# A change to a kernel

A Trainium2 kernel in Tile for eight cores. Each change is traced through the code before it is run; then its result is given, and at the end why.

## The inputs

From the reference program:

~~~python
kernel_name = 'mk_cond_seq_d2_seqx_r4_c5be8f'
~~~

The reference program's inputs, by name, type and shape, before any split over the cores:

~~~text
x: bfloat16 [64, 64, 256]
cond_256: bfloat16 [64, 64]
L0_cond_norm_w: bfloat16 [256, 64]
L0_cond_up_w: bfloat16 [2048, 256]
L0_cond_down_w: bfloat16 [256, 1024]
L1_cond_Wd: bfloat16 [128, 256]
L1_cond_bd: bfloat16 [128]
L1_cond_Wu: bfloat16 [256, 128]
L1_cond_bu: bfloat16 [256]
L1_cond_Wdd: bfloat16 [32768, 64]
L1_cond_bdd: bfloat16 [32768]
L1_cond_Wdu: bfloat16 [32768, 64]
L1_cond_bdu: bfloat16 [32768]
~~~

## The kernel

This version passes the check below. Lines that stand in the diff are not repeated here, as marked.

~~~python
import concourse.bass as bass
import concourse.tile as tile
from concourse import mybir
from concourse.masks import make_identity
AF = mybir.ActivationFunctionType
ALU = mybir.AluOpType
AX = mybir.AxisListType
BF = mybir.dt.bfloat16
F16 = mybir.dt.float16
F32 = mybir.dt.float32
ALL = ("core_a", "core_b", "hbm")
GROUPS = [list(range(8))]
# ... lines 13 to 19 stand in the diff
        "L1_cond_Wdd": (ALL, None),
        "L1_cond_bdd": (ALL,),
        "L1_cond_Wdu": (ALL, None),
        "L1_cond_bdu": (ALL,),
    }
def kernel(tc: tile.TileContext, ins: dict, outs: list) -> None:
    nc = tc.nc
    x = ins["x"]
    cond = ins["cond_256"]
    norm_w = ins["L0_cond_norm_w"]
    up_w = ins["L0_cond_up_w"]
    down_w = ins["L0_cond_down_w"]
    Wd, bd = ins["L1_cond_Wd"], ins["L1_cond_bd"]
    Wu, bu = ins["L1_cond_Wu"], ins["L1_cond_bu"]
    Wdd, bdd = ins["L1_cond_Wdd"], ins["L1_cond_bdd"]
    Wdu, bdu = ins["L1_cond_Wdu"], ins["L1_cond_bdu"]
    out = outs[0]
    E = mybir.EngineType
    with (
        tc.sbuf_pool(name="const", bufs=1) as cp,
        tc.sbuf_pool(name="work", bufs=2) as wp,
# ... lines 41 to 61 stand in the diff
        wu_n = cp.tile([32, 128], BF, name="wu_n")
        bdu_n = cp.tile([32, 128], BF, name="bdu_n")
        bd_sb = cp.tile([128, 1], BF, name="bd_sb")
        bu_sb = cp.tile([128, 256], BF, name="bu_sb")
# ... lines 66 to 98 stand in the diff
                cc.wait_inc(cc.sems[i], 16, acquire=[dst[:]])
# ... lines 100 to 139 stand in the diff
                    for t in range(2):
# ... lines 141 to 266 stand in the diff
                x1v = x1s[t][:].rearrange("q (p t) -> q t p", t=2)
# ... lines 268 to 274 stand in the diff
                    bb = t * 2 + b
                    for dt in range(2):
                        nc.tensor.matmul(
# ... lines 278 to 302 stand in the diff
            sw = cp.tile([128, 1], F32, name="sw")
            nc.vector.reciprocal(out=sw[:], in_=mw[:])
            tq = cp.tile([128, 256], BF, name="tq")
            nc.vector.tensor_scalar(out=tq[:], in0=dnT[:], scalar1=sw[:], scalar2=192.0, op0=ALU.mult, op1=ALU.add)
# ... lines 307 to 362 stand in the diff
~~~

## The check

Each version is built for the chip and then run in the instruction-level simulator with its race detector on. The run must end, and the outputs must be finite and agree with the reference within bounds. A version can fail by a data race, a semaphore race, a deadlock, NaN or inf, wrong values, a read of memory that it has not written, or a refusal by the build. The simulator fills memory that was never written with NaN and refuses most reads of bytes that still belong to an earlier tile. Tile gives a tile its slot at its first write; tiles of one tag take their slots in the order in which the code first writes them, while other ready work may be reordered; a deadlock over slots is found when the kernel is built. The race detector takes semaphore waits and drains, with what follows from them, as order. Queue order serves between TensorE's matmuls and transposes, except in the row-tile case below; on another engine it does not order a compute instruction's write after an earlier compute instruction's read, whatever the distance. It also counts as data races, when nothing orders them, two engines on one PSUM bank and 32-partition quadrant, reads included; two matmuls from different row tiles of one tiling mode into one bank and quadrant; and two Pool instructions in which different Q7 cores both read or both write the same 16 partitions, the cores being counted from each operand's start partition. A wait on an engine's compute instruction covers its earlier compute instructions. Most reads of SBUF or PSUM bytes last written under another tensor's name are refused, padding included.

## Change 1, to the kernel above

~~~diff
--- before.py
+++ after.py
@@ -13,7 +13,6 @@
 def input_shard_spec():
     return {
         "x": (ALL, None, None),
-        "L0_cond_up_w": (ALL, None),
         "L0_cond_down_w": (None, ALL),
         "L1_cond_Wd": (ALL, None),
         "L1_cond_Wu": (ALL, None),
@@ -41,21 +40,21 @@
         tc.psum_pool(name="ps", bufs=2) as pp,
         tc.manual_schedule(engines={E.PE, E.Activation, E.DVE, E.Pool, E.SP}),
     ):
-        upS = [cp.tile([128, 129], F32, name="upS0"), cp.tile([128, 128], F32, name="upS1")]
-        upT = [cp.tile([128, 8, 129], F32, name="upT0"), cp.tile([128, 8, 128], F32, name="upT1")]
+        asum = cp.tile([128, 1], F32, name="asum")
+        asums = cp.tile([128, 8, 1], F32, name="asums")
         dnS = cp.tile([128, 256], BF, name="dnS")
         wdT = cp.tile([128, 8, 256], BF, name="wdT")
         gsrc = [cp.tile([128, 8, 256], BF, name=f"gsrc{w}") for w in range(2)]
         grecv = [cp.tile([128, 8, 256], BF, name=f"grecv{w}") for w in range(2)]
         fin = [cp.tile([128, 256], BF, name=f"fin{t}") for t in range(4)]
         every = [cp.tile([128, 8, 256], BF, name=f"every{t}") for t in range(4)]
-        up_sb = cp.tile([128, 2, 256], BF, name="up_sb")
+        up_sb = [[cp.tile([128, 4, 256], BF, name=f"up_sb{hf}{g}") for g in range(2)] for hf in range(2)]
+        upT = [[cp.tile([128, 2, 512], BF, name=f"upT{hf}{g}") for g in range(2)] for hf in range(2)]
         dn_sb = cp.tile([128, 2, 128], BF, name="dn_sb")
         cond2 = cp.tile([64, 2, 64], BF, name="cond2")
         wdd = cp.tile([128, 32, 64], BF, name="wdd")
         x_sb = cp.tile([128, 4, 256], BF, name="x_sb")
         nw = cp.tile([128, 2, 64], BF, name="nw")
-        cown = cp.tile([8, 2, 64], BF, name="cown")
         wdu = cp.tile([128, 32, 64], BF, name="wdu")
         wd_n = cp.tile([16, 256], BF, name="wd_n")
         bdd_n = cp.tile([16, 256], BF, name="bdd_n")
@@ -66,33 +65,35 @@
         idb = cp.tile([128, 128], BF, name="idb")
         idf = cp.tile([128, 128], F32, name="idf")
         idh = cp.tile([128, 128], F16, name="idh")
-        BD = cp.tile([128, 2, 64], BF, name="BD")
-        BDo = cp.tile([128, 2, 8], BF, name="BDo")
+        cTs = cp.tile([128, 64], BF, name="cTs")
+        cTu = cp.tile([128, 64], BF, name="cTu")
         ones = cp.tile([128, 128], F32, name="ones")
         mhalf = cp.tile([128, 4], F32, name="mhalf")
         warm = cp.tile([128, 8], F32, name="warm")
         wz = cp.tile([128, 512], BF, name="wz")
-        dTp = [cp.tile([128, 2, 128], BF, name=f"dTp{i}") for i in range(2)]
         nc.vector.memset(warm[:], 0.0)
         nc.vector.memset(wz[:], 0.0)
-        nc.scalar.activation(out=warm[:], in_=warm[:], func=AF.Gelu)
-        nc.sync.dma_start(out=up_sb[:], in_=up_w[:, :].rearrange("(j p) d -> p j d", p=128))
-        nc.scalar.dma_start(out=dn_sb[:], in_=down_w[:, :].rearrange("(t p) f -> p t f", p=128))
-        nc.sync.dma_start(out=wdd[:], in_=Wdd[:, :].rearrange("(p j) h -> p j h", j=32))
+        nc.vector.memset(ones[:], 1.0)
+        def up_load(hf, g):
+            r0 = (1024 if g == 0 else 0) + hf * 512
+            nc.sync.dma_start(out=up_sb[hf][g][:], in_=up_w[r0:r0 + 512, :].rearrange("(j p) d -> p j d", p=128))
+        up_load(0, 0)
         nc.scalar.dma_start(out=cond2[:], in_=cond[:, :].rearrange("b (o h) -> b o h", o=1).broadcast_to([64, 2, 64]))
         nc.sync.dma_start(out=x_sb[:], in_=x[:, :, :].rearrange("b s d -> (b s) d").rearrange("(t p) d -> p t d", p=128))
         nc.scalar.dma_start(out=nw[:], in_=norm_w[:, :].rearrange("(t p) h -> p t h", p=128))
-        pid = nc.scalar.partition_id()
-        nc.scalar.dma_start(out=cown[:], in_=cond[bass.ds(pid * 8, 8), :].rearrange("b (o h) -> b o h", o=1).broadcast_to([8, 2, 64]))
-        for tl in (BD, BDo):
-            nc.vector.memset(tl[:], 0.0)
-        nc.vector.memset(ones[:], 1.0)
+        nc.scalar.activation(out=warm[:], in_=warm[:], func=AF.Gelu)
+        up_load(0, 1)
+        nc.sync.dma_start(out=dn_sb[:], in_=down_w[:, :].rearrange("(t p) f -> p t f", p=128))
+        up_load(1, 0)
+        up_load(1, 1)
+        nc.sync.dma_start(out=wdd[:], in_=Wdd[:, :].rearrange("(p j) h -> p j h", j=32))
+        pid = nc.vector.partition_id()
         wps = pp.tile([128, 512], F32, name="wps", tag="gp")
-        for i in range(6):
+        for i in range(5):
             nc.tensor.matmul(wps[:], lhsT=wz[:, 0:128], rhs=wz[:], start=True, stop=True)
         with tc.collective(
-            replica_groups=GROUPS, sems=9,
-            shared_outs=[upT[0][:], upT[1][:], wdT[:], grecv[0][:], grecv[1][:]] + [e[:] for e in every],
+            replica_groups=GROUPS, sems=8,
+            shared_outs=[asums[:], wdT[:], grecv[0][:], grecv[1][:]] + [e[:] for e in every],
         ) as cc:
             def gather(i, dst, src):
                 cc.remote_dma_broadcast_einops(dst[:], src[:], remote_sem=cc.sems[i], repeat="R p f -> S p R f")
@@ -100,40 +101,46 @@
             make_identity(nc, idb[:])
             nc.gpsimd.dma_start(out=bdd_n[:], in_=bdd[:].rearrange("(n d) -> n d", d=256))
             nc.gpsimd.dma_start(out=wd_n[:], in_=Wd[:, :])
-            nc.gpsimd.memset(mhalf[:], -0.5)
-            nc.vector.tensor_copy(out=idf[:], in_=idb[:])
-            nc.vector.tensor_copy(out=idh[:], in_=idb[:])
-            junk2 = cp.tile([128, 256], BF, name="junk2")
-            asum = cp.tile([128, 1], F32, name="asum")
-            nc.scalar.activation(out=junk2[:], in_=dn_sb[:].rearrange("p t f -> p (t f)"), func=AF.Abs, accum_out=asum[:])
-            nc.scalar.copy(out=upS[0][:, 128:129], in_=asum[:])
-            for j in range(2):
-                tpu = pp.tile([128, 2, 128], BF, name="tpu", tag="tr")
-                for dt in range(2):
-                    nc.tensor.transpose(tpu[:, dt, :], up_sb[:, j, dt * 128:(dt + 1) * 128], idb[:])
-                nc.vector.tensor_copy(out=upS[j][:, 0:128].bitcast(BF), in_=tpu[:].rearrange("p t f -> p (t f)"))
-                gather(j, upT[j], upS[j])
-            nc.vector.memset(wdu[:, 0, 0:2], 0.0)
-            for q in range(2):
-                nc.sync.dma_start(out=wdu[:, q * 16:(q + 1) * 16, :], in_=Wdu[q * 2048:(q + 1) * 2048, :].rearrange("(d p) h -> p d h", p=128))
             nc.gpsimd.dma_start(out=bdu_n[:], in_=bdu[:].rearrange("(d n) -> d n", n=128))
             nc.gpsimd.dma_start(out=wu_n[:], in_=Wu[:, :])
-            for i in range(2):
-                nc.gpsimd.memset(dTp[i][:], 0.0)
-            ctp = pp.tile([128, 64], BF, name="ctp", tag="mm")
-            nc.tensor.transpose(ctp[:], cond2[:].rearrange("b j h -> b (j h)"), idb[:64, :64])
-            nc.vector.tensor_scalar(out=BD[0:64, 0, :], in0=ctp[0:64, :], scalar1=0.1, scalar2=None, op0=ALU.mult)
-            nc.vector.tensor_scalar(out=BD[64:128, 1, :], in0=ctp[64:128, :], scalar1=0.1, scalar2=None, op0=ALU.mult)
-            tpd = pp.tile([128, 256], BF, name="tpd", tag="mm")
-            for dt in range(2):
-                nc.tensor.transpose(tpd[:, dt * 128:(dt + 1) * 128], dn_sb[:, dt, :], idb[:])
-            dnT = cp.tile([128, 256], BF, name="dnT")
-            nc.scalar.copy(out=dnT[:], in_=tpd[:])
+            nc.gpsimd.memset(mhalf[:], -0.5)
+            nc.vector.tensor_copy(out=idh[:], in_=idb[:])
+            nc.vector.tensor_copy(out=idf[:], in_=idb[:])
+            ups = {}
+            def up_t(hf, g):
+                tp = pp.tile([128, 2, 4, 128], BF, name="tpu", tag="tr")
+                for k in range(2):
+                    for j in range(4):
+                        nc.tensor.transpose(tp[:, k, j, :], up_sb[hf][g][:, j, k * 128:(k + 1) * 128], idb[:])
+                ups[hf, g] = tp
+            def up_c(hf, g, eng):
+                o, i_ = upT[hf][g][:], ups[hf, g][:].rearrange("p k j f -> p k (j f)")
+                if eng == "v":
+                    nc.vector.tensor_copy(out=o, in_=i_)
+                else:
+                    nc.scalar.copy(out=o, in_=i_)
+            hT = cp.tile([128, 2, 512], BF, name="hT")
+            sc = cp.tile([128, 2, 8], F32, name="sc")
+            xps = {}
+            def x_t(tt):
+                xp = pp.tile([128, 2, 4, 64], BF, name="xp", tag="vp")
+                for dt in range(2):
+                    for u in range(2):
+                        nc.tensor.transpose(xp[:, dt, 2 * u:2 * u + 2, :].rearrange("p b s -> p (b s)"), x_sb[:, tt * 2 + u, dt * 128:(dt + 1) * 128], idb[:])
+                xps[tt] = xp
+            def x_c(tt):
+                for dt in range(2):
+                    nc.vector.tensor_tensor(
+                        out=hT[:, dt, tt * 256:(tt + 1) * 256].rearrange("p (b s) -> p b s", b=4),
+                        in0=xps[tt][:, dt, :, :],
+                        in1=sc[:, dt, tt * 4:(tt + 1) * 4].rearrange("p (b o) -> p b o", o=1).broadcast_to([128, 4, 64]),
+                        op=ALU.mult)
             wT = [cp.tile([128, 2048], BF, name=f"wT{w}") for w in range(2)]
             bases = [cp.tile([128, 32], F32, name=f"base{w}") for w in range(2)]
+            base_n = cp.tile([16, 256], F32, name="base_n")
+            base_un = cp.tile([32, 128], F32, name="base_un")
             def gen_base(w):
                 if w == 0:
-                    base_n = cp.tile([16, 256], F32, name="base_n")
                     nc.vector.scalar_tensor_tensor(out=base_n[:], in0=bdd_n[:], scalar=0.1, in1=wd_n[:], op0=ALU.mult, op1=ALU.add)
                     base_nv = base_n[:].rearrange("n (p t) -> n t p", t=2)
                     bpd = pp.tile([128, 2, 16], F32, name="bpd", tag="mm")
@@ -141,126 +148,107 @@
                         nc.tensor.transpose(bpd[:, t, :], base_nv[:, t, :], idf[:16, :16])
                     nc.vector.tensor_copy(out=bases[0][:].rearrange("p (n t) -> p n t", t=2), in_=bpd[:].rearrange("p t n -> p n t"))
                 else:
-                    base_un = cp.tile([32, 128], F32, name="base_un")
                     nc.vector.scalar_tensor_tensor(out=base_un[:], in0=bdu_n[:], scalar=0.1, in1=wu_n[:], op0=ALU.mult, op1=ALU.add)
                     bpu = pp.tile([128, 32], F32, name="bpu", tag="mm")
                     nc.tensor.transpose(bpu[:], base_un[:], idf[:32, :32])
                     nc.vector.tensor_copy(out=bases[1][:], in_=bpu[:])
-            def gen_t(w, g):
+            def gen_t(w, g, eng="a"):
                 src = wdd if w == 0 else wdu
                 tp = pp.tile([128, 8, 128], BF, name="tp", tag="tr")
                 for i in range(8):
                     e = g * 8 + i
                     nc.tensor.transpose(tp[:, i, :], src[:, 2 * e:2 * e + 2, :].rearrange("p s h -> p (s h)"), idb[:])
                 if w == 0:
-                    nc.scalar.copy(out=wT[0][:].rearrange("q (p j) -> q j p", j=16)[:, g * 8:(g + 1) * 8, :], in_=tp[:])
-                else:
-                    nc.scalar.copy(out=wT[1][:, g * 1024:(g + 1) * 1024], in_=tp[:].rearrange("q i p -> q (i p)"))
-            def gen_m(w, m):
+                    o, i_ = wT[0][:].rearrange("q (p j) -> q j p", j=16)[:, g * 8:(g + 1) * 8, :], tp[:]
+                else:
+                    o, i_ = wT[1][:, g * 1024:(g + 1) * 1024], tp[:].rearrange("q i p -> q (i p)")
+                if eng == "a":
+                    nc.scalar.copy(out=o, in_=i_)
+                else:
+                    nc.vector.tensor_copy(out=o, in_=i_)
+            def gen_m(w, m, eng="v"):
                 mp = pp.tile([128, 4, 2, 64], F32, name="mp", tag="mm")
                 for i in range(4):
                     e = m * 4 + i
-                    nc.tensor.matmul(mp[:, i, :, :].rearrange("p s b -> p (s b)"), lhsT=wT[w][:, e * 128:(e + 1) * 128], rhs=BD[:].rearrange("p s b -> p (s b)"), start=True, stop=True)
+                    for s in range(2):
+                        nc.tensor.matmul(mp[:, i, s, :], lhsT=wT[w][s * 64:(s + 1) * 64, e * 128:(e + 1) * 128], rhs=cTs[s * 64:(s + 1) * 64, :], start=True, stop=True)
                 k0 = m * 8
                 if w == 0:
                     o4 = gsrc[0][:].rearrange("p s (k b) -> p k s b", b=8)[:, k0:k0 + 8]
                 else:
                     o4 = gsrc[1][:].rearrange("p s (b k) -> p k s b", k=32)[:, k0:k0 + 8]
-                nc.vector.tensor_tensor(
-                    out=o4, in0=mp[:].rearrange("p i t (s b) -> p (i t) s b", b=8),
-                    in1=bases[w][:, k0:k0 + 8].rearrange("p (k s b) -> p k s b", s=1, b=1).broadcast_to([128, 8, 8, 8]),
-                    op=ALU.add)
+                bs = bases[w][:, k0:k0 + 8].rearrange("p (k s b) -> p k s b", s=1, b=1).broadcast_to([128, 8, 8, 8])
+                if eng == "v":
+                    nc.vector.tensor_tensor(out=o4, in0=mp[:].rearrange("p i t (s b) -> p (i t) s b", b=8), in1=bs, op=ALU.add)
+                else:
+                    gt = wp.tile([128, 512], BF, name="gt", tag="gt")
+                    nc.scalar.copy(out=gt[:], in_=mp[:].rearrange("p i t c -> p (i t c)"))
+                    nc.gpsimd.tensor_tensor(out=o4, in0=gt[:].rearrange("p (k s b) -> p k s b", s=8, b=8), in1=bs, op=ALU.add)
             def gen_x(w):
                 cc.remote_dma_broadcast_einops(grecv[w][:], gsrc[w][:], remote_sem=cc.sems[2 + w], rearrange="R p S f -> S p R f")
                 cc.wait_inc(cc.sems[2 + w], 16, acquire=[grecv[w][:]])
-            gen_base(0)
-            gen_t(0, 0)
-            gen_t(0, 1)
-            ss = cp.tile([128, 4], F32, name="ss")
-            for t in range(4):
-                junk = wp.tile([128, 256], BF, name="junk")
-                nc.scalar.activation(out=junk[:], in_=x_sb[:, t, :], func=AF.Square, accum_out=ss[:, t:t + 1])
-            nwp = pp.tile([128, 128], BF, name="nwp", tag="mm")
-            nc.tensor.transpose(nwp[:], nw[:].rearrange("p t h -> p (t h)"), idb[:])
-            nwT = cp.tile([128, 128], BF, name="nwT")
-            nc.vector.tensor_copy(out=nwT[:], in_=nwp[:])
-            cop = pp.tile([128, 8], BF, name="cop", tag="mm")
-            nc.tensor.transpose(cop[:], cown[:].rearrange("b j h -> b (j h)"), idb[:8, :8])
-            nc.vector.tensor_copy(out=BDo[0:64, 0, :], in_=cop[0:64, :])
-            nc.vector.tensor_copy(out=BDo[64:128, 1, :], in_=cop[64:128, :])
-            scp = pp.tile([128, 2, 8], F32, name="scp", tag="mm")
-            nc.tensor.matmul(scp[:].rearrange("p t b -> p (t b)"), lhsT=nwT[:], rhs=BDo[:].rearrange("p t b -> p (t b)"), start=True, stop=True)
-            sc = cp.tile([128, 2, 8], F32, name="sc")
-            nc.vector.tensor_scalar(out=sc[:], in0=scp[:], scalar1=1.0, scalar2=None, op0=ALU.add)
-            hT = cp.tile([128, 2, 512], BF, name="hT")
-            for tt in range(2):
-                xp = pp.tile([128, 2, 4, 64], BF, name="xp", tag="tr")
-                for dt in range(2):
-                    for u in range(2):
-                        nc.tensor.transpose(xp[:, dt, 2 * u:2 * u + 2, :].rearrange("p b s -> p (b s)"), x_sb[:, tt * 2 + u, dt * 128:(dt + 1) * 128], idb[:])
-                for dt in range(2):
-                    nc.vector.tensor_tensor(
-                        out=hT[:, dt, tt * 256:(tt + 1) * 256].rearrange("p (b s) -> p b s", b=4),
-                        in0=xp[:, dt, :, :],
-                        in1=sc[:, dt, tt * 4:(tt + 1) * 4].rearrange("p (b o) -> p b o", o=1).broadcast_to([128, 4, 64]),
-                        op=ALU.mult)
-            ms = cp.tile([128, 4], F32, name="ms")
-            nc.vector.tensor_scalar(out=ms[:], in0=ss[:], scalar1=1.0 / 256, scalar2=1e-6, op0=ALU.mult, op1=ALU.add)
-            r = cp.tile([128, 4], F32, name="r")
-            nc.gpsimd.tensor_tensor(out=r[:], in0=ms[:], in1=mhalf[:], op=ALU.pow)
-            gen_m(0, 0)
-            gen_m(0, 1)
-            hs, gps, vps, qqs, dqs, x1s, x1bs, qTs, x1Ts = {}, {}, {}, {}, {}, {}, {}, {}, {}
-            upv = [
-                upT[0][:, :, 0:128].bitcast(BF).rearrange("p r (t f) -> p r t f", t=2),
-                upT[1][:].bitcast(BF).rearrange("p r (t f) -> p r t f", t=2),
-            ]
+            hs, qqs, dqs, x1s, x1bs, qTs, x1Ts, vg, ms_, tps, dTs = ({} for _ in range(11))
             e0 = cp.tile([128, 4], F32, name="e0")
             rm = cp.tile([128, 4], F32, name="rm")
             mw = cp.tile([128, 1], F32, name="mw")
+            ss = cp.tile([128, 4], F32, name="ss")
+            ms = cp.tile([128, 4], F32, name="ms")
+            r = cp.tile([128, 4], F32, name="r")
             def U(t, hf):
                 if hf == 0:
-                    hs[t] = wp.tile([128, 1024], BF, name="h", tag="h", bufs=3)
+                    hs[t] = wp.tile([128, 1026], BF, name="h", tag="h", bufs=4)
                 gp = pp.tile([128, 512], F32, name="gp", tag="gp")
                 vp = pp.tile([128, 512], F32, name="vp", tag="vp")
-                for k in range(2):
-                    nc.tensor.matmul(gp[:].rearrange("p (r f) -> p r f", r=4), lhsT=hT[:, k, t * 128:(t + 1) * 128], rhs=upv[hf][:, 4:8, k, :], start=(k == 0), stop=(k == 1))
-                for k in range(2):
-                    nc.tensor.matmul(vp[:].rearrange("p (r f) -> p r f", r=4), lhsT=hT[:, k, t * 128:(t + 1) * 128], rhs=upv[hf][:, 0:4, k, :], start=(k == 0), stop=(k == 1))
+                for g, ps in ((0, gp), (1, vp)):
+                    for k in range(2):
+                        nc.tensor.matmul(ps[:], lhsT=hT[:, k, t * 128:(t + 1) * 128], rhs=upT[hf][g][:, k, :], start=(k == 0), stop=(k == 1))
                 gl = wp.tile([128, 512], BF, name="gl", tag="gl")
                 nc.scalar.activation(out=gl[:], in_=gp[:], func=AF.Gelu, scale=r[:, t:t + 1])
-                return vp, gl
-            def H(t, hf, vg):
-                vp, gl = vg
+                vg[t, hf] = (vp, gl)
+            def H(t, hf):
+                vp, gl = vg[t, hf]
                 nc.vector.tensor_tensor(out=hs[t][:, hf * 512:(hf + 1) * 512], in0=vp[:], in1=gl[:], op=ALU.mult)
-            def R(t):
+            def R(t, hf):
+                if hf == 0:
+                    nc.vector.tensor_reduce(out=hs[t][:, 1024:1025], in_=hs[t][:, 0:512], axis=AX.X, op=ALU.max, apply_absolute_value=True)
+                    return
                 am = wp.tile([128, 1], F32, name="am", tag="am")
-                nc.vector.tensor_reduce(out=am[:], in_=hs[t][:], axis=AX.X, op=ALU.max, apply_absolute_value=True)
+                nc.vector.tensor_reduce(out=am[:], in_=hs[t][:, 512:1025], axis=AX.X, op=ALU.max, apply_absolute_value=True)
                 m = wp.tile([128, 1], F32, name="m", tag="m")
                 nc.vector.tensor_scalar(out=m[:], in0=am[:], scalar1=e0[:, t:t + 1], scalar2=1.0 / 127.0, op0=ALU.max, op1=ALU.mult)
                 s_ = wp.tile([128, 1], F32, name="s_", tag="s_")
                 nc.vector.reciprocal(out=s_[:], in_=m[:])
                 qqs[t] = wp.tile([128, 1024], F16, name="qq", tag="qq")
-                nc.vector.tensor_scalar(out=qqs[t][:], in0=hs[t][:], scalar1=s_[:], scalar2=1536.0, op0=ALU.mult, op1=ALU.add)
-                dqs[t] = wp.tile([128, 1], F32, name="dq", tag="dq")
+                dqs[t] = wp.tile([128, 1], F32, name="dq", tag="dq", bufs=4)
+                if t < 3:
+                    nc.gpsimd.tensor_scalar(out=qqs[t][:], in0=hs[t][:, 0:1024], scalar1=s_[:], scalar2=1536.0, op0=ALU.mult, op1=ALU.add)
+                else:
+                    for u in range(2):
+                        nc.vector.tensor_scalar(out=qqs[t][:, u * 512:(u + 1) * 512], in0=hs[t][:, u * 512:(u + 1) * 512], scalar1=s_[:], scalar2=1536.0, op0=ALU.mult, op1=ALU.add)
                 nc.gpsimd.tensor_tensor(out=dqs[t][:], in0=m[:], in1=rm[:, t:t + 1], op=ALU.mult)
             def Q(t):
-                tp = pp.tile([128, 8, 128], F16, name="tpq", tag="tr")
-                for j in range(8):
-                    nc.tensor.transpose(tp[:, j, :], qqs[t][:, j * 128:(j + 1) * 128], idh[:])
                 qTs[t] = wp.tile([128, 8, 128], BF, name="qT", tag="qT")
                 if t < 3:
+                    tp = pp.tile([128, 8, 128], F16, name="tpq", tag="tr")
+                    for j in range(8):
+                        nc.tensor.transpose(tp[:, j, :], qqs[t][:, j * 128:(j + 1) * 128], idh[:])
                     nc.scalar.activation(out=qTs[t][:], in_=tp[:], func=AF.Copy, bias=-1536.0)
                 else:
-                    nc.vector.tensor_scalar(out=qTs[t][:, 0:5, :], in0=tp[:, 0:5, :], scalar1=-1536.0, scalar2=None, op0=ALU.add)
-                    nc.scalar.activation(out=qTs[t][:, 5:8, :], in_=tp[:, 5:8, :], func=AF.Copy, bias=-1536.0)
+                    for u in range(2):
+                        tp = pp.tile([128, 4, 128], F16, name="tpq", tag="tr")
+                        for j in range(4):
+                            nc.tensor.transpose(tp[:, j, :], qqs[t][:, (u * 4 + j) * 128:(u * 4 + j + 1) * 128], idh[:])
+                        if u == 0:
+                            nc.scalar.activation(out=qTs[t][:, 0:4, :], in_=tp[:], func=AF.Copy, bias=-1536.0)
+                        else:
+                            nc.vector.tensor_scalar(out=qTs[t][:, 4:8, :], in0=tp[:], scalar1=-1536.0, scalar2=None, op0=ALU.add)
             def D(t):
                 dp = pp.tile([128, 256], F32, name="dp", tag="mm")
                 for j in range(8):
-                    nc.tensor.matmul(dp[:], lhsT=qTs[t][:, j, :], rhs=wdT[:, 2 * (j % 4) + j // 4, :], start=(j == 0), stop=(j == 7))
-                x1s[t] = wp.tile([128, 256], BF, name="x1", tag="x1")
+                    nc.tensor.matmul(dp[:], lhsT=qTs[t][:, j, :], rhs=wdT[:, j, :], start=(j == 0), stop=(j == 7))
+                x1s[t] = wp.tile([128, 256], BF, name="x1", tag="x1", bufs=4)
                 nc.vector.scalar_tensor_tensor(out=x1s[t][:], in0=dp[:], scalar=dqs[t][:], in1=x_sb[:, t, :], op0=ALU.mult, op1=ALU.add)
-                x1bs[t] = wp.tile([128, 256], F32, name="x1b", tag="x1b")
+                x1bs[t] = wp.tile([128, 256], F32, name="x1b", tag="x1b", bufs=4)
                 nc.gpsimd.tensor_tensor(out=x1bs[t][:], in0=x1s[t][:], in1=bu_sb[:], op=ALU.add)
             def X(t):
                 xtp = pp.tile([128, 2, 128], BF, name="xtp", tag="tr")
@@ -268,7 +256,10 @@
                 for dt in range(2):
                     nc.tensor.transpose(xtp[:, dt, :], x1v[:, dt, :], idb[:])
                 x1Ts[t] = wp.tile([128, 2, 128], BF, name="x1T", tag="x1T")
-                nc.scalar.copy(out=x1Ts[t][:], in_=xtp[:])
+                if t < 3:
+                    nc.scalar.copy(out=x1Ts[t][:], in_=xtp[:])
+                else:
+                    nc.vector.tensor_copy(out=x1Ts[t][:], in_=xtp[:])
             def N(t):
                 np_ = pp.tile([128, 128], F32, name="np_", tag="mm")
                 for b in range(2):
@@ -278,25 +269,59 @@
                             np_[:, b * 64:(b + 1) * 64],
                             lhsT=grecv[0][:].rearrange("p r (n t b) -> p (r n) t b", b=8, t=2)[:, :, dt, bb],
                             rhs=x1Ts[t][:, dt, b * 64:(b + 1) * 64], start=(dt == 0), stop=(dt == 1))
-                nc.scalar.activation(
-                    out=dTp[t % 2][:].rearrange("p b (k s) -> p (b k) s", s=64)[:, 0:4:3, :],
-                    in_=np_[:].rearrange("p (b s) -> p b s", b=2), func=AF.Relu, bias=bd_sb[:])
+                dTs[t] = wp.tile([128, 128], BF, name="dT", tag="dT", bufs=4)
+                nc.scalar.activation(out=dTs[t][:], in_=np_[:], func=AF.Relu, bias=bd_sb[:])
             def P(t):
                 upp = pp.tile([128, 256], F32, name="upp", tag="mm")
                 for b in range(2):
                     bb = t * 2 + b
-                    nc.tensor.matmul(upp[:].rearrange("p (r k) -> p r k", r=8), lhsT=dTp[t % 2][:, b, :], rhs=grecv[1][:].rearrange("p r (b k) -> p r b k", b=8)[:, :, bb, :], start=(b == 0), stop=(b == 1))
+                    nc.tensor.matmul(upp[b * 64:(b + 1) * 64, :].rearrange("p (r k) -> p r k", r=8), lhsT=dTs[t][:, b * 64:(b + 1) * 64], rhs=grecv[1][:].rearrange("p r (b k) -> p r b k", b=8)[:, :, bb, :], start=True, stop=True)
                 nc.vector.tensor_tensor(out=fin[t][:], in0=upp[:], in1=x1bs[t][:], op=ALU.add)
-                gather(5 + t, every[t], fin[t])
+                gather(4 + t, every[t], fin[t])
                 ofl = out[:, :, :].rearrange("b s d -> (b s) d").rearrange("(r t p) d -> t p r d", r=8, t=4)
                 nc.sync.dma_start(out=ofl[t], in_=every[t][:])
-            a = U(0, 0)
-            gen_m(0, 2)
-            gen_m(0, 3)
-            gen_x(0)
-            H(0, 0, a)
+            up_t(0, 0)
+            up_c(0, 0, "v")
+            ctp = pp.tile([128, 64], BF, name="ctp", tag="mm")
+            nc.tensor.transpose(ctp[:], cond2[:].rearrange("b j h -> b (j h)"), idb[:64, :64])
+            nwp = pp.tile([128, 128], BF, name="nwp", tag="mm")
+            nc.tensor.transpose(nwp[:], nw[:].rearrange("p t h -> p (t h)"), idb[:])
+            nc.vector.tensor_copy(out=cTu[:], in_=ctp[:])
+            nwT = cp.tile([128, 128], BF, name="nwT")
+            nc.vector.tensor_copy(out=nwT[:], in_=nwp[:])
+            x_t(0)
+            scp = pp.tile([128, 2, 64], F32, name="scp", tag="mm")
+            for dt in range(2):
+                nc.tensor.matmul(scp[:, dt, :], lhsT=nwT[dt * 64:(dt + 1) * 64, :], rhs=cTu[dt * 64:(dt + 1) * 64, :], start=True, stop=True)
+            nc.vector.tensor_scalar(out=sc[:], in0=scp[:, :, bass.ds(pid * 8, 8)], scalar1=1.0, scalar2=None, op0=ALU.add)
+            x_c(0)
+            nc.vector.tensor_scalar(out=cTs[:], in0=cTu[:], scalar1=0.1, scalar2=None, op0=ALU.mult)
+            up_t(0, 1)
+            up_c(0, 1, "v")
+            x_t(1)
+            for t in range(4):
+                junk = wp.tile([128, 256], BF, name="junk")
+                nc.scalar.activation(out=junk[:], in_=x_sb[:, t, :], func=AF.Square, accum_out=ss[:, t:t + 1])
+            nc.vector.tensor_scalar(out=ms[:], in0=ss[:], scalar1=1.0 / 256, scalar2=1e-6, op0=ALU.mult, op1=ALU.add)
+            nc.gpsimd.tensor_tensor(out=r[:], in0=ms[:], in1=mhalf[:], op=ALU.pow)
+            x_c(1)
+            junk2 = cp.tile([128, 256], BF, name="junk2")
+            nc.scalar.activation(out=junk2[:], in_=dn_sb[:].rearrange("p t f -> p (t f)"), func=AF.Abs, accum_out=asum[:])
+            gather(0, asums, asum)
+            U(0, 0)
+            up_t(1, 0)
+            up_c(1, 0, "a")
+            H(0, 0)
+            tpd = pp.tile([128, 256], BF, name="tpd", tag="mm")
+            for dt in range(2):
+                nc.tensor.transpose(tpd[:, dt * 128:(dt + 1) * 128], dn_sb[:, dt, :], idb[:])
+            dnT = cp.tile([128, 256], BF, name="dnT")
+            nc.vector.tensor_copy(out=dnT[:], in_=tpd[:])
+            up_t(1, 1)
+            up_c(1, 1, "v")
+            R(0, 0)
             smp = pp.tile([128, 8], F32, name="smp", tag="mm")
-            nc.tensor.matmul(smp[:], lhsT=ones[:], rhs=upT[0][:, :, 128:129].rearrange("p r o -> p (r o)"), start=True, stop=True)
+            nc.tensor.matmul(smp[:], lhsT=ones[:], rhs=asums[:].rearrange("p r o -> p (r o)"), start=True, stop=True)
             sms = cp.tile([128, 1], F32, name="sms")
             nc.vector.tensor_reduce(out=sms[:], in_=smp[:], axis=AX.X, op=ALU.add)
             nc.vector.tensor_scalar(out=mw[:], in0=sms[:], scalar1=1.0 / (256 * 1024), scalar2=1e-5, op0=ALU.mult, op1=ALU.max)
@@ -307,56 +332,70 @@
             tq2 = cp.tile([128, 256], BF, name="tq2")
             nc.vector.tensor_scalar(out=tq2[:], in0=tq[:], scalar1=193.0, scalar2=191.0, op0=ALU.min, op1=ALU.max)
             nc.vector.tensor_scalar(out=dnS[:], in0=tq2[:], scalar1=-192.0, scalar2=None, op0=ALU.add)
-            gather(4, wdT, dnS)
+            gather(1, wdT, dnS)
+            nc.vector.memset(wdu[:, 0, 0:2], 0.0)
+            for q in range(2):
+                nc.sync.dma_start(out=wdu[:, q * 16:(q + 1) * 16, :], in_=Wdu[q * 2048:(q + 1) * 2048, :].rearrange("(d p) h -> p d h", p=128))
+            nc.gpsimd.dma_start(out=bu_sb[:], in_=bu[:].rearrange("(o d) -> o d", o=1).broadcast_to([128, 256]))
+            nc.gpsimd.dma_start(out=bd_sb[:], in_=bd[:].rearrange("(p o) -> p o", o=1))
             ir = cp.tile([128, 4], F32, name="ir")
             nc.vector.reciprocal(out=ir[:], in_=r[:])
             nc.vector.tensor_scalar(out=e0[:], in0=ir[:], scalar1=1e-5, scalar2=None, op0=ALU.mult)
             nc.vector.tensor_scalar(out=rm[:], in0=r[:], scalar1=mw[:], scalar2=None, op0=ALU.mult)
-            nc.gpsimd.dma_start(out=bu_sb[:], in_=bu[:].rearrange("(o d) -> o d", o=1).broadcast_to([128, 256]))
-            nc.gpsimd.dma_start(out=bd_sb[:], in_=bd[:].rearrange("(p o) -> p o", o=1))
-            b_ = U(0, 1)
-            H(0, 1, b_)
-            a = U(1, 0)
-            R(0)
-            H(1, 0, a)
+            U(0, 1)
+            gen_base(0)
+            gen_t(0, 0)
+            H(0, 1)
+            gen_t(0, 1)
+            R(0, 1)
+            U(1, 0)
+            gen_m(0, 0)
+            H(1, 0)
+            gen_m(0, 1)
+            R(1, 0)
+            U(1, 1)
+            Q(0)
+            gen_m(0, 2)
+            gen_m(0, 3)
+            H(1, 1)
+            gen_x(0)
+            R(1, 1)
+            U(2, 0)
             gen_base(1)
             gen_t(1, 0)
-            b_ = U(1, 1)
+            H(2, 0)
+            D(0)
             gen_t(1, 1)
-            H(1, 1, b_)
-            Q(0)
+            R(2, 0)
+            U(2, 1)
             gen_m(1, 0)
+            X(0)
             gen_m(1, 1)
-            R(1)
+            H(2, 1)
+            Q(1)
             gen_m(1, 2)
             gen_m(1, 3)
+            R(2, 1)
             gen_x(1)
-            a = U(2, 0)
-            H(2, 0, a)
-            D(0)
-            b_ = U(2, 1)
-            X(0)
-            Q(1)
-            H(2, 1, b_)
             N(0)
-            R(2)
-            a = U(3, 0)
+            U(3, 0)
+            D(1)
+            H(3, 0)
+            X(1)
+            U(3, 1)
+            R(3, 0)
+            H(3, 1)
+            Q(2)
+            N(1)
+            R(3, 1)
             P(0)
-            H(3, 0, a)
-            D(1)
-            b_ = U(3, 1)
-            X(1)
-            Q(2)
-            H(3, 1, b_)
-            N(1)
-            R(3)
+            D(2)
             P(1)
-            D(2)
             X(2)
+            Q(3)
             N(2)
+            D(3)
             P(2)
-            Q(3)
-            D(3)
             X(3)
             N(3)
             P(3)
~~~

### Trace

1. The hunks in order.
- Shard spec: `L0_cond_up_w` becomes whole on each core.
- Tiles: `upS` and the gathered `upT` go. `asum`/`asums`, four `up_sb` and four local `upT` come in. `BD`, `BDo`, `cown` and `dTp` go; `cTs` and `cTu` come in.
- Loads are reordered, `pid` moves to `nc.vector`, and the collective goes from 9 to 8 semaphores.
- Helpers: `up_t`, `up_c`, `x_t`, `x_c`; `gen_m` now issues two matmuls per `e`, each over half the partitions; `gen_t`/`gen_m` gain an `eng` argument.
- `U`, `H`, `R`, `Q`, `D`, `X`, `N` and `P` are rewritten: `h` is 1026 wide with bufs 4, `R` is split in two, `P` writes two partition halves.
- The `scp` product becomes two 64-row matmuls, read through `bass.ds(pid * 8, 8)`.
- The main sequence is reordered.

2. Does the whole `up_w` feed the right columns? `r0 = (1024 if g == 0 else 0) + hf * 512`; `g`=0 feeds `gp` (Gelu), `g`=1 feeds `vp`. The old gate read ranks 4 to 7, which are rows 1024 to 2047. `hf`=1, `g`=0 gives rows 1536 to 2047. `up_t` writes `tp[:, k, j, :]` and `up_c` flattens it to 512 columns in row order. `h` columns are now in natural order, so chunk `j` belongs to core `j`'s columns of `down_w`. `rhs=wdT[:, j, :]` matches this; the old `2 * (j % 4) + j // 4` followed the old interleaving. The indices agree.

3. Do the semaphores line up? `gather(0, asums, asum)`, `gather(1, wdT, dnS)`, `gen_x` on 2 and 3, `gather(4 + t, ...)` on 4 to 7. That makes eight, each used once, with `sems=8`. The list `shared_outs` names `asums`, `wdT`, both `grecv` and every `every`, which covers all the destinations. No index is shared.

4. Do the PSUM slots fit? The printed tags are gp, vp, tr and mm with bufs=2: eight banks. `tpu` is 2*4*128*2 = 2048 bytes, one bank; `tpq` with 8*128*2 is 2048; `xp` is 1024; `mp` is 4*2*64*4 = 2048; `scp` is 2*64*4 = 512. Each fits in one bank.

5. Can slot order deadlock? On vp: `x_t(0)`, `x_t(1)`, then `U(0,0)`. Its `vp` takes the slot of `x_t(0)`, freed by `x_c(0)`, which is issued earlier. `U(0,1)` takes that of `x_t(1)`, freed by `x_c(1)`. `U(1,0)` needs `H(0,0)`, which precedes it, and `U(3,1)` needs `H(2,1)`, likewise earlier. On tr, `up_t(1,0)` is the third tile and needs `up_c(0,0,"v")`, which is earlier. On qq, `R(2,1)` follows `Q(0)` and `R(3,1)` follows `Q(1)`. No cycle shows.

6. Are the `h` bytes written before they are read? `R(t, 0)` writes `hs[t][:, 1024:1025]` and reads 0:512, which `H(t, 0)` wrote. `R(t, 1)` reads 512:1025: `H(t, 1)` wrote 512 to 1023 and `R(t, 0)` wrote 1024. Column 1025 is never read. The reduction is a maximum, so a bf16 output adds only the rounding of an already bf16 value.

7. `P(t)`: the two matmuls have `lhsT=dTs[t][:, b * 64:(b + 1) * 64]`, 128 rows each, and outputs at partitions 0 to 63 and 64 to 127. The contraction spans all rows, so these are column tiles. They touch different quadrants of the bank, and the clearing by `start=True` stays within the quadrants written. This place is clean, and no partial sum is lost.

8. The `scp` pair needs the same question on the row side:
`nc.tensor.matmul(scp[:, dt, :], lhsT=nwT[dt * 64:(dt + 1) * 64, :], rhs=cTu[dt * 64:(dt + 1) * 64, :], start=True, stop=True)`.
For `dt`=0, the operands start at partition 0 with 64 rows: row tile 0, 64 rows by 128 columns. For `dt`=1, they start at partition 64: row tile 64 of the same mode. The Trainium skill's TensorE page says the row position follows from where `lhsT` and `rhs` start in SBUF. Outputs: both go to 128 partitions of `scp`, bytes 0 to 255 and 256 to 511 of one bank. So all four quadrants and the bank are shared, with different row tiles.

9. Does anything order the two? Both are on PE, back to back. The inputs `nwT` and `cTu` are complete for both at the same point, so the second has no new wait on another engine. The columns are disjoint, so no data dependency asks for one. The check says that queue order serves between TensorE instructions except across row tiles. The Trainium skill's PSUM page says that different row tiles may not access one bank at the same time and that software must synchronise them; it measured the collision error or silently wrong sums. Tile leaves two TensorE instructions to queue order, and `scp` is one tile holding both outputs. Nothing closes this suspicion.

10. Does it recur? `gen_m` has `for s in range(2)` with `lhsT=wT[w][s * 64:(s + 1) * 64, ...]`, `rhs=cTs[s * 64:(s + 1) * 64, :]`, out `mp[:, i, s, :]`. First trip `i`=0: `s`=0 writes bytes 0 to 255 from row tile 0, `s`=1 writes bytes 256 to 511 from row tile 64. Middle trip `i`=2: bytes 1024 and up, again alternating. Last trip `i`=3, `s`=1 ends at 2047. That is eight matmuls alternating row tiles in one bank, for eight calls. The old `BD` was block-diagonal, with zeros filling the other half, so each matmul used all 128 rows; that has been taken out.

11. Remaining places. `bass.ds(pid * 8, 8)` with `pid` up to 7 reaches column 63 of 64: in bounds, and `pid` comes from `nc.vector`, the engine that reads. On Pool, `qqs` reads `hs` in SBUF, and the `gen_m` Pool branch is never called with anything but "v", so no Pool operand is in PSUM. `asum` is written by `accum_out` before `gather(0)`. The SBUF growth is moderate; the total is not formed here.

12. Weighing: no build refusal or slot cycle shows in the printed lines, and the values would be right if the matmuls ran one after another. The fault met first is the `scp` pair, on every schedule, followed by `gen_m`. The forecast is that the race detector reports two matmuls from different row tiles in one PSUM bank and quadrant.

Verdict before the run: it fails with a data race (chance of passing: 4 in 100).

### Result

The version failed with a data race.

~~~text
concourse.bass_interp.WorkerRaceCondition: Worker process crashed during simulation: 1 (exit code 1), 2 (exit code 1), 3 (exit code 1), 4 (exit code 1), 5 (exit code 1), 6 (exit code 1), 7 (exit code 1), 8 (exit code 1)
Worker 1 raised bass_rust.PsumBankConflict: PSUM bank conflict (core 0): PE WRITE(scp_221) and the earlier PE WRITE(scp_221) both use PSUM bank 4, partitions 0-31, and nothing orders them: the earlier instruction is PE instruction #40 and engine PE is only synchronized with PE instructions through #30. PSUM collision: two Tensor Engine matmuls from different row tiles (stationary operands at SBUF partitions 0 and 64, tiling mode 64x128) write the same PSUM bank quadrant (partitions 0-127 and 0-127) without ordering. The PE array runs different row tiles of one tiling mode concurrently; on trn2 [cut]
Prior Instruction I-222 :  PE Matmult out=[dt.float32@scp_221_set:[[128, 128], [1, 64]]] in=[dt.bfloat16@cTu_145_set:[[64, 64], [1, 64]], dt.bfloat16@nwT_214_set:[[128, 64], [1, 128]]] start_tensor_calc=True stop_tensor_calc=True tile_size=(64, 128) tile_position=(0, 0) ldweights=False  layer=timed_kernel
Current Instruction I-223 :  PE Matmult out=[dt.float32@scp_221_set+64:[[128, 128], [1, 64]]] in=[dt.bfloat16@cTu_145_set+4096:[[64, 64], [1, 64]], dt.bfloat16@nwT_214_set+8192:[[128, 64], [1, 128]]] start_tensor_calc=True stop_tensor_calc=True tile_size=(64, 128) tile_position=(64, 0) ldweights=False  update:S[PE_88]+=6 layer=timed_kernel
Prior Instruction Traceback:
File "kernel.py", line 295, in kernel
nc.tensor.matmul(scp[:, dt, :], lhsT=nwT[dt * 64:(dt + 1) * 64, :], rhs=cTu[dt * 64:(dt + 1) * 64, :], start=True, stop=True)
~~~

## Trying a fix

Step 8 found this fault, and step 10 its repeat in `gen_m`. The message names both writes of `scp_221` in bank 4, I-222 at `tile_position=(0, 0)` and I-223 at `(64, 0)`; it is cut after "on trn2". A repair must give each row tile its own PSUM tile, in both places.

~~~diff
--- before.py
+++ after.py
@@ -168,9 +168,4 @@
                     nc.vector.tensor_copy(out=o, in_=i_)
             def gen_m(w, m, eng="v"):
-                mp = pp.tile([128, 4, 2, 64], F32, name="mp", tag="mm")
-                for i in range(4):
-                    e = m * 4 + i
-                    for s in range(2):
-                        nc.tensor.matmul(mp[:, i, s, :], lhsT=wT[w][s * 64:(s + 1) * 64, e * 128:(e + 1) * 128], rhs=cTs[s * 64:(s + 1) * 64, :], start=True, stop=True)
                 k0 = m * 8
                 if w == 0:
@@ -178,11 +173,17 @@
                 else:
                     o4 = gsrc[1][:].rearrange("p s (b k) -> p k s b", k=32)[:, k0:k0 + 8]
-                bs = bases[w][:, k0:k0 + 8].rearrange("p (k s b) -> p k s b", s=1, b=1).broadcast_to([128, 8, 8, 8])
-                if eng == "v":
-                    nc.vector.tensor_tensor(out=o4, in0=mp[:].rearrange("p i t (s b) -> p (i t) s b", b=8), in1=bs, op=ALU.add)
-                else:
-                    gt = wp.tile([128, 512], BF, name="gt", tag="gt")
-                    nc.scalar.copy(out=gt[:], in_=mp[:].rearrange("p i t c -> p (i t c)"))
-                    nc.gpsimd.tensor_tensor(out=o4, in0=gt[:].rearrange("p (k s b) -> p k s b", s=8, b=8), in1=bs, op=ALU.add)
+                for h in range(2):
+                    mp = pp.tile([128, 4, 64], F32, name="mp", tag="mm")
+                    for i in range(4):
+                        e = m * 4 + i
+                        nc.tensor.matmul(mp[:, i, :], lhsT=wT[w][h * 64:(h + 1) * 64, e * 128:(e + 1) * 128], rhs=cTs[h * 64:(h + 1) * 64, :], start=True, stop=True)
+                    oh = o4[:, h:8:2]
+                    bs = bases[w][:, k0 + h:k0 + 8:2].rearrange("p (k s b) -> p k s b", s=1, b=1).broadcast_to([128, 4, 8, 8])
+                    if eng == "v":
+                        nc.vector.tensor_tensor(out=oh, in0=mp[:].rearrange("p i (s b) -> p i s b", b=8), in1=bs, op=ALU.add)
+                    else:
+                        gt = wp.tile([128, 256], BF, name="gt", tag="gt")
+                        nc.scalar.copy(out=gt[:], in_=mp[:].rearrange("p i c -> p (i c)"))
+                        nc.gpsimd.tensor_tensor(out=oh, in0=gt[:].rearrange("p (k s b) -> p k s b", s=8, b=8), in1=bs, op=ALU.add)
             def gen_x(w):
                 cc.remote_dma_broadcast_einops(grecv[w][:], gsrc[w][:], remote_sem=cc.sems[2 + w], rearrange="R p S f -> S p R f")
@@ -291,8 +292,8 @@
             nc.vector.tensor_copy(out=nwT[:], in_=nwp[:])
             x_t(0)
-            scp = pp.tile([128, 2, 64], F32, name="scp", tag="mm")
             for dt in range(2):
-                nc.tensor.matmul(scp[:, dt, :], lhsT=nwT[dt * 64:(dt + 1) * 64, :], rhs=cTu[dt * 64:(dt + 1) * 64, :], start=True, stop=True)
-            nc.vector.tensor_scalar(out=sc[:], in0=scp[:, :, bass.ds(pid * 8, 8)], scalar1=1.0, scalar2=None, op0=ALU.add)
+                scp = pp.tile([128, 64], F32, name="scp", tag="mm")
+                nc.tensor.matmul(scp[:], lhsT=nwT[dt * 64:(dt + 1) * 64, :], rhs=cTu[dt * 64:(dt + 1) * 64, :], start=True, stop=True)
+                nc.vector.tensor_scalar(out=sc[:, dt, :], in0=scp[:, bass.ds(pid * 8, 8)], scalar1=1.0, scalar2=None, op0=ALU.add)
             x_c(0)
             nc.vector.tensor_scalar(out=cTs[:], in0=cTu[:], scalar1=0.1, scalar2=None, op0=ALU.mult)
~~~

Each bank now holds one row tile's output, and a slot's reuse waits for the DVE read that itself waited for the matmuls. Tag mm keeps two slots; every new tile is read before the next is allocated, so no slot cycle arises. `h:8:2` with the base columns keeps k = 2i + h. The risks are the strided slices (the old code sliced by a step too), the register-offset PSUM read and a second fault hidden in the large rewrite. Chance of passing: 77 in 100.

The patched version passed the check.

The run confirms a cure for the simulator; the patched version was not run on a chip. Both sites passed together, so neither hunk is proven alone. In `gen_m` one half's four matmuls now all precede the other's, which gives up most of the alternation of row tiles, and the DVE adds double. Separate PSUM tiles are not the only repair, as the "must" before the run has it: matmuls over all 128 rows, or a real wait between the two row tiles, would also meet the rule.

## Why change 1 failed

The check decides it: queue order serves between TensorE instructions except across row tiles, and the Trainium skill's PSUM page leaves that ordering to software. Before the change the block-diagonal `BD` and `BDo` kept every such matmul on all 128 rows, so these lines had no row tiles. A chip would likely be harmed too: the page measured error 1004 for such pairs at 4 or more fp32 columns.

The trace in hindsight. Steps 8 and 9 decided it, and both hold. Step 10's second site, `gen_m`, was not reached by the first run; the patched version splits it too. The passing run also settles for the simulator step 7's column tiles. Step 11's `bass.ds(pid * 8, 8)` read is settled only in its patched form, one `scp` tile at a time. The SBUF total in step 11 was not formed.

To carry over. When a change cuts a full 128-row matmul into row tiles, list each part's start partition, output bank and output quadrants. Matmuls from different row tiles of one tiling mode may share a bank and quadrant only if a wait or an explicit drain orders them, since PE queue order and disjoint columns do not. In Tile, a PSUM tile of its own for each row tile keeps them apart.
